# A change to a kernel

A Trainium2 kernel in raw Bass. Each change is traced through the code before it is run; then its result is given, and at the end why.

## The inputs

The reference program's inputs, by name, type and shape:

~~~text
x: float32 [16, 128, 128]
cond_1024: float32 [16, 128]
ctx_768: float32 [16, 128, 96]
L0_xcond_ln1_w: float32 [128]
L0_xcond_ln1_b: float32 [128]
L0_xcond_g1_w: float32 [128, 128]
L0_xcond_g1_b: float32 [128]
L0_xcond_b1_w: float32 [128, 128]
L0_xcond_b1_b: float32 [128]
L0_xcond_ln2_w: float32 [128]
L0_xcond_ln2_b: float32 [128]
L0_xcond_g2_w: float32 [128, 128]
L0_xcond_g2_b: float32 [128]
L0_xcond_b2_w: float32 [128, 128]
L0_xcond_b2_b: float32 [128]
L0_xcond_sa_wq: float32 [128, 1024]
L0_xcond_sa_wkv: float32 [128, 2048]
L0_xcond_sa_wo: float32 [1024, 128]
L0_xcond_sa_bo: float32 [128]
L0_xcond_ca_lnc_w: float32 [96]
L0_xcond_ca_lnc_b: float32 [96]
L0_xcond_ca_wq: float32 [128, 1024]
L0_xcond_ca_wkv: float32 [96, 2048]
L0_xcond_ca_wo: float32 [1024, 128]
L0_xcond_ca_bo: float32 [128]
L0_xcond_ff_w1: float32 [128, 512]
L0_xcond_ff_b1: float32 [512]
L0_xcond_ff_w2: float32 [512, 128]
L0_xcond_ff_b2: float32 [128]
L1_xcond_W_ada: float32 [128, 768]
L1_xcond_b_ada: float32 [768]
L1_xcond_W_qkv: float32 [128, 384]
L1_xcond_b_qkv: float32 [384]
L1_xcond_W_proj: float32 [128, 128]
L1_xcond_b_proj: float32 [128]
L1_xcond_W_ctx: float32 [96, 128]
L1_xcond_b_ctx: float32 [128]
L1_xcond_W_q: float32 [128, 128]
L1_xcond_W_k: float32 [128, 128]
L1_xcond_W_v: float32 [128, 128]
L1_xcond_W_out: float32 [128, 128]
L1_xcond_b_out: float32 [128]
L1_xcond_W_fc1: float32 [128, 512]
L1_xcond_b_fc1: float32 [512]
L1_xcond_W_fc2: float32 [512, 128]
L1_xcond_b_fc2: float32 [128]
L2_xcond_n1_w: float32 [128, 256]
L2_xcond_n1_b: float32 [256]
L2_xcond_n2_w: float32 [128, 256]
L2_xcond_n2_b: float32 [256]
L2_xcond_n3_w: float32 [128, 256]
L2_xcond_n3_b: float32 [256]
L2_xcond_q1: float32 [128, 1024]
L2_xcond_k1: float32 [128, 1024]
L2_xcond_v1: float32 [128, 1024]
L2_xcond_o1_w: float32 [1024, 128]
L2_xcond_o1_b: float32 [128]
L2_xcond_q2: float32 [128, 1024]
L2_xcond_k2: float32 [96, 1024]
L2_xcond_v2: float32 [96, 1024]
L2_xcond_o2_w: float32 [1024, 128]
L2_xcond_o2_b: float32 [128]
L2_xcond_ff_w1: float32 [128, 1024]
L2_xcond_ff_b1: float32 [1024]
L2_xcond_ff_w2: float32 [512, 128]
L2_xcond_ff_b2: float32 [128]
L3_xcond_adaln_w: float32 [1152, 128]
L3_xcond_adaln_b: float32 [1152]
L3_xcond_qn_w: float32 [8]
L3_xcond_qn_b: float32 [8]
L3_xcond_kn_w: float32 [8]
L3_xcond_kn_b: float32 [8]
L3_xcond_ca_in_w: float32 [384, 128]
L3_xcond_ca_in_b: float32 [384]
L3_xcond_ca_out_w: float32 [128, 128]
L3_xcond_ca_out_b: float32 [128]
L3_xcond_cond_w: float32 [128, 96]
L3_xcond_cond_b: float32 [128]
L3_xcond_w1: float32 [512, 128]
L3_xcond_w3: float32 [512, 128]
L3_xcond_w2: float32 [128, 512]
~~~

## The kernel

This version passes the check below. Parts that the changes do not touch are left out, as marked.

~~~python
import concourse.bass as bass
from concourse import mybir
from contextlib import ExitStack
import numpy as np
S, N, D, CD = 16, 128, 128, 96
H, DH, HD = 16, 64, 8
MID = H * DH
PAIRS = S // 2
BANKS, BANK = 8, 512
T4 = 4
KIND = ["rope", "rope", "ff", "small", "small", "ff", "flat", "flat", "ff", "small", "small", "ff"]
CROSS = [False, True, False] * 4
LAST = len(KIND) - 1
EPS = [1e-5] * 3 + [1e-6] * 3 + [1e-5] * 3 + [1e-6] * 3
EPS_CTX = 1e-5
EPS_HEAD = 1e-6
MODPAIR = [0, 0, 1, 2, 3, 4, 5, 6, 7, 8, 9, 10]
NMOD = 11
L3_SELF, L3_CROSS, L3_FF = 9, 10, 11
L2_FF = 8
VEC = {n: i for i, n in enumerate(
    ["ln1_w", "ln1_b", "ln2_w", "ln2_b"]
# ... lines 23 to 25 left out
ROW = {n: i for i, n in enumerate(
    ["o0", "o1", "o2", "o3", "o4", "o5", "o6", "o7", "o8", "o10", "bv1", "bv3", "g0", "g1", "g2"])}
OUT_ROW = ["o0", "o1", "o2", "o3", "o4", "o5", "o6", "o7", "o8", None, "o10", None]
# ... lines 29 to 33 left out
NCONST = _c
RING = 6
HOP = 0.2
TABLE_LOAD = 1.3
LEAD = 7.5
PE, DVE, ACTE, POOL = "TensorE", "VectorE", "ScalarE", "GpSimd"
def steps_of(b, par):
    k = KIND[b]
    out = []
    def add(engine, step, cost, *after):
        out.append(((engine, step, b, par), cost, [a if len(a) == 4 else (*a, b, par) for a in after]))
    add(DVE, "stats", 0.75 if b else 1.5, *([(DVE, "sum", b - 1, par)] if b else []))
    add(POOL, "power", 0.4 if b else 0.8, (DVE, "stats"))
    add(DVE, "norm", 0.3, (POOL, "power"))
    add(PE, "T", 0.15, (DVE, "norm"))
    add(DVE, "T", 0.25, (PE, "T"))
    if k in ("rope", "flat"):
        source = (DVE, "T")
        if k == "rope" and CROSS[b]:
# ... lines 53 to 63 left out
                add(DVE, n, 0.6, (PE, n))
        for i in range(4):
            add(PE, f"VW{i}", 0.9, source, (DVE, "T"))
            add(ACTE, f"VW{i}", 0.55, (PE, f"VW{i}"))
        for i in range(2):
            q = [(ACTE, f"{n}T{i}") if k == "rope" else (DVE, f"{n}{i}") for n in "QK"]
            add(PE, f"S{2 * i}", 1.75, *q)
    elif k == "small":
        if b == L3_SELF:
            add(PE, "HC", 0.25, (DVE, "T"))
            add(DVE, "HC", 0.5, (PE, "HC"))
            add(PE, "VAR", 0.25, (DVE, "HC"))
            add(DVE, "heads", 4.5, (PE, "VAR"))
            add(PE, "G", 0.9, (PE, "T"))
            add(DVE, "G", 0.5, (PE, "G"))
            add(PE, "V", 0.15, (DVE, "T"))
            ready = (DVE, "heads")
        else:
# ... lines 82 to 84 left out
                add(DVE, "C", 0.25, (PE, "C"))
                source = (DVE, "C")
            add(PE, "QK", 0.5, (DVE, "T"), source)
            add(DVE, "QK", 1.2, (PE, "QK"))
            add(PE, "V", 0.25, (DVE, "T"), source)
            ready = (DVE, "QK")
        add(DVE, "V", 0.9, (PE, "V"))
# ... lines 92 to 111 left out
        return out
    for g in range(4):
        s = f"S{g // 2 * 2}" if k != "small" else f"S{g}"
        add(DVE, f"max{g}", 0.65, (PE, s))
        add(ACTE, f"exp{g}", 1.45, (DVE, f"max{g}"))
        add(DVE, f"rcp{g}", 0.12, (ACTE, f"exp{g}"))
        add(POOL, f"prob{g}", 1.05, (DVE, f"rcp{g}"))
        add(PE, f"PT{g}", 0.45, (POOL, f"prob{g}"), *([(PE, ["QT0", "QT1", "KT0", "KT1"][g])] if k == "rope" else []))
        add(DVE, f"PT{g}", 0.65, (PE, f"PT{g}"))
        values = (DVE, "V") if k == "small" else (ACTE, f"VW{g}")
        add(PE, f"MX{g}", 0.45 if k == "small" else 0.9, (DVE, f"PT{g}"), values, *([(PE, f"MX{g - 1}")] if g else []))
    if k == "small":
# ... lines 124 to 129 left out
def units_of(key):
    _, step, b, par = key
    if step[0] == "S" and KIND[b] != "small":
        return [step, f"S{int(step[1]) + 1}"]
    if step[:2] == "MX":
        return ["PV"] if step == "MX0" else []
    return [step]
def unit_read(key):
    engine, step, b, par = key
    if engine in (PE, POOL) or step in ("stats", "norm") or step[:3] in ("max", "rcp"):
        return None
    if step[:3] == "exp":
        return "S" + step[3]
    if step == "heads":
        return "VAR"
    if step == "sum":
        return "D" if KIND[b] == "ff" else "PJ" if KIND[b] == "small" else "PV"
    if engine == ACTE and b == L3_FF:
        return None
    return step
def table_of(key):
    engine, step, b, _ = key
    if engine != ACTE or step[0] not in "eU":
        return None
    return {2: "gelu", 5: "gelu_tanh", 8: "gelu"}.get(b, "exp")
def schedule():
    cost, after, users, way = {}, {}, {}, {}
    for par in range(2):
# ... lines 158 to 163 left out
    def length(key):
        if key not in way:
            way[key] = cost[key] + max([length(u) + HOP for u in users.get(key, [])], default=0)
        return way[key]
# ... lines 168 to 196 left out
        _, key, start, banks = best
        e, _, b, par = key
# ... lines 199 to 214 left out
def is_rope_product(key):
    return key[0] == DVE and KIND[key[2]] == "rope" and key[1] in ("Q0", "Q1", "K0", "K1")
ORDER, BANK_OF = schedule()
UNIT, PER_TURN = {}, [0] * BANKS
# ... lines 219 to 223 left out
SETUP_UNITS = 17
SETUP = [(SETUP_UNITS - b + BANKS - 1) // BANKS for b in range(BANKS)]
def signals_of(engine, step, b):
    if step in ("stats", "power", "norm"):
        return {step: 1 if b else 2}
    if step[:3] in ("max", "rcp"):
        return {step[:3]: 1}
    if engine == POOL:
        return {"prob" if step[0] == "p" else "rotated": 1}
    if engine == DVE and step == "HC":
        return {"squares": 1}
    if step == "heads":
        return {"heads": 1}
    if engine == DVE and step == "V":
        return {"values": 1}
    if engine == ACTE and step == "U0" and b == L3_FF:
        return {"tanh": 1}
    return {}
AT, TOTAL = {}, {}
for _engine in ORDER:
    for _, _step, _b, _par in ORDER[_engine]:
        for _n, _k in signals_of(_engine, _step, _b).items():
            TOTAL[_n] = TOTAL.get(_n, 0) + _k
            AT[_n, _step, _b, _par] = TOTAL[_n]
ROPE = [_key for _key in ORDER[DVE] if is_rope_product(_key)]
DVE_STEPS = 108
WEIGHTS = ["wq0", "wk0", "cq0", "ck0", "f10", "f20",
           "qkv1", "proj1", "ctx1", "cqkv1", "out1", "f11", "f21",
           "wq2", "wk2", "cq2", "ck2", "f12", "f22",
           "gate3", "cond3", "cqkv3", "out3", "f13", "f23"]
LAYER_OF = {n: int(n[-1]) for n in WEIGHTS}
LAYER_COUNT = [sum(l == i for l in LAYER_OF.values()) for i in range(4)]
def tile_of(g, j):
    return DH * (g % 2), T4 * (g // 2) + j
def build(nc, x, ctx, ctx_t, cond_t, vecs, lnc, rows, consts, setup_w, w, out):
    fp32 = mybir.dt.float32
    int32 = mybir.dt.int32
    ALU = mybir.AluOpType
    ACT = mybir.ActivationFunctionType
    AX = mybir.AxisListType.X
    stack = ExitStack()
    with stack:
        def sb(name, *shape):
            return stack.enter_context(nc.sbuf_tensor(name, list(shape), fp32))
        def sem(name):
            return stack.enter_context(nc.semaphore(name))
        W = {n: sb("w_" + n, *a.shape) for n, a in w.items()}
        M = {n: sb("m_" + n, r, H * D) for n, r in (("sa0", D), ("ca0", CD), ("sa2", D), ("ca2", CD))}
        C = sb("consts", 128, NCONST)
        V = sb("vecs", 128, len(VEC))
        LNC = sb("lnc", CD, 2)
        R = sb("rows", 128, len(ROW) * D)
        mod = sb("mod", 128, S, 2 * NMOD)
        condT = sb("condT", 128, S)
        siluT = sb("siluT", 128, S)
# ... lines 279 to 282 left out
        def pair(name, *shape):
            return [sb(f"{name}{p}", *shape) for p in range(2)]
        xin = pair("xin", N, D)
        cin = pair("cin", N, CD)
        ctxT = pair("ctxT", CD, N)
        X = pair("X", N, D)
        xb = pair("xb", N, D)
        gb = pair("gb", N, D)
        xn = pair("xn", N, D)
        cn = pair("cn", N, CD)
        hT = pair("hT", D, N)
        kvT = pair("kvT", D, N)
        modc = pair("modc", 128, 2 * NMOD)
        cb = pair("cb", 128, N)
        gates = pair("gates", N, 3 * D)
        st = pair("st", 128, 2, 6)
        mv = pair("mv", 128, 2, 2)
        ve = pair("ve", 128, 2)
        rstd = pair("rstd", 128, 2)
# ... lines 302 to 307 left out
        VW = pair("VW", N, H * D)
        E = pair("E", N, H, N)
        PT = pair("PT", N, H * N)
# ... lines 311 to 324 left out
        for n, src in setup_w.items():
# ... lines 326 to 334 left out
        ps = stack.enter_context(nc.psum_tensor("ps", [128, BANKS, BANK], fp32))
# ... lines 336 to 340 left out
        x_loaded = [sem(f"x_loaded{p}") for p in range(2)]
# ... lines 342 to 345 left out
        signal = {n: sem(n + "_ready") for n in (
            "stats",
            "power",
            "norm",
            "rotated",
            "max",
# ... lines 352 to 354 left out
            "heads",
            "values",
            "tanh")}
        dve_step = sem("dve_step")
        out_ready = [sem(f"out_ready{p}") for p in range(2)]
        out_done = [sem(f"out_done{p}") for p in range(2)]
        def bank(u, a=0, b=BANK):
            return ps[:, u[0], a:b]
        def c(name):
            return C[:, CONST[name]]
        def v(name):
            return V[:, VEC[name]:VEC[name] + 1]
        def row(name, n=1):
            return R[:, ROW[name] * D:(ROW[name] + n) * D]
        def written(u):
            return SETUP[u[0]] + u[1] + 1
        def vacant(u):
            return SETUP[u[0]] + u[1]
        def latest_first(*units):
            return sorted(units, reverse=True)
        waited = {}
        def fresh(eng, semaphore, count):
            covered = waited.get((eng, semaphore.name), 0) >= count
            if not covered:
                waited[eng, semaphore.name] = count
            return not covered
        block = stack.enter_context(nc.Block())
        @block.sync
        def _(sp):
            def at(dram, i):
                return dram[bass.ds(i, 1)].rearrange("a n d -> (a n) d")
            sp.dma_start(condT[:, :], cond_t).then_inc(small_loaded, 16)
            sp.dma_start(V[:, :], vecs).then_inc(small_loaded, 16)
            sp.dma_start(stage["mod_lin"], setup_w["mod_lin"]).then_inc(setup_loaded["mod"], 16)
            sp.dma_start(stage["mod_silu"], setup_w["mod_silu"]).then_inc(setup_loaded["mod"], 16)
            for n in ("sa0", "ca0", "sa2", "ca2"):
                for k in ("vt_", "wo_"):
                    sp.dma_start(stage[k + n], setup_w[k + n].rearrange("(t p) i -> p t i", t=8))\
                      .then_inc(setup_loaded[n], 16)
                if n == "sa0":
                    sp.dma_start(C[:, :], consts).then_inc(small_loaded, 16)
                    sp.dma_start(LNC[:, :], lnc).then_inc(small_loaded, 16)
                    sp.dma_start(R[:, :], rows.partition_broadcast(128)).then_inc(small_loaded, 16)
                    for p in range(2):
                        sp.dma_start(xin[p][:, :], x[p]).then_inc(x_loaded[p], 16)
                        sp.dma_start(cin[p][:, :], ctx[p]).then_inc(x_loaded[p], 16)
            for n in W:
                sp.dma_start(W[n][:], w[n]).then_inc(layer_loaded[LAYER_OF[n]], 16)
            for p in range(2):
                sp.dma_start(ctxT[p][:, :], ctx_t[p]).then_inc(ctxT_loaded[p], 16)
            with sp.Fori(0, PAIRS - 1) as it:
                read = [sp.snap(it * TOTAL["norm"] + AT["norm", "norm", 0, p]) for p in range(2)]
                stored = sp.snap(it * 16 + 16)
                produced = sp.snap(it + 1)
                this = [it * 2 + p for p in range(2)]
                following = [it * 2 + (2 + p) for p in range(2)]
                for p in range(2):
                    sp.wait_ge(signal["norm"], read[p])
                    sp.dma_start(xin[p][:, :], at(x, following[p])).then_inc(x_loaded[p], 16)
                    sp.dma_start(cin[p][:, :], at(ctx, following[p])).then_inc(x_loaded[p], 16)
                for p in range(2):
                    sp.wait_ge(out_ready[p], produced)
                    sp.dma_start(at(out, this[p]), X[p][:, :]).then_inc(out_done[p], 16)
                for p in range(2):
                    sp.wait_ge(out_done[p], stored)
                    sp.dma_start(ctxT[p][:, :], at(ctx_t, following[p])).then_inc(ctxT_loaded[p], 16)
            for p in range(2):
                sp.wait_ge(out_ready[p], PAIRS)
                sp.dma_start(out[S - 2 + p], X[p][:, :]).then_inc(out_done[p], 16)
            for p in range(2):
                sp.wait_ge(out_done[p], 16 * PAIRS)
        @block.tensor
        def _(pe):
            mm = nc.tensor.matmul
            def set_up():
                pe.wait_ge(small_loaded, 16 * 5)
                pe.wait_ge(setup_loaded["mod"], 32)
                pe.wait_ge(silu_ready, 1)
                lin = silu = 0
                for i in range(22):
                    if i < 4 or 10 <= i < 16:
                        lhs, rhs, lin = stage["mod_lin"][:, lin * D:(lin + 1) * D], condT, lin + 1
                    else:
                        lhs, rhs, silu = stage["mod_silu"][:, silu * D:(silu + 1) * D], siluT, silu + 1
                    last = mm(ps[:, 0, i * S:(i + 1) * S], lhs, rhs[:, :], start=True, stop=True)
                last.then_inc(bank_full[0], 1)
                u = 1
                for n in ("sa0", "ca0", "sa2", "ca2"):
                    pe.wait_ge(setup_loaded[n], 32)
                    rows_ = M[n].shape[0]
                    for g in (0, 2):
                        for i in range(2):
                            if u + i >= BANKS:
                                pe.wait_ge(bank_drained[(u + i) % BANKS], (u + i) // BANKS)
                        for j in range(T4):
                            for i in range(2):
                                p0, t = tile_of(g + i, j)
                                last = mm(ps[0:rows_, (u + i) % BANKS, j * D:(j + 1) * D],
                                          stage["vt_" + n][p0:p0 + DH, t, :], stage["wo_" + n][p0:p0 + DH, t, :],
                                          start=True, stop=True)
                                if j == T4 - 1:
                                    last.then_inc(bank_full[(u + i) % BANKS], 1)
                        u += 2
            def step_of(it, step, b, par):
# ... lines 459 to 463 left out
                    if fresh(pe, bank_drained[unit[0]], vacant(unit)):
                        pe.wait_ge(bank_drained[unit[0]], it * PER_TURN[unit[0]] + vacant(unit))
                if step == "T":
                    count = AT["norm", "norm", b, par] - (1 if b == 0 else 0)
                    if fresh(pe, signal["norm"], count):
                        pe.wait_ge(signal["norm"], it * TOTAL["norm"] + count)
                    nc.tensor.transpose(bank(u, 0, N), xn[par][:, :], c("ident")).then_inc(bank_full[u[0]], 1)
                    if b % 3 == 0 and par == first_par[b]:
                        pe.wait_ge(layer_loaded[b // 3], 16 * LAYER_COUNT[b // 3])
                elif step == "CT":
                    count = AT["norm", "norm", 0, par]
                    if fresh(pe, signal["norm"], count):
                        pe.wait_ge(signal["norm"], it * TOTAL["norm"] + count)
                    nc.tensor.transpose(ps[0:CD, u[0], 0:N], cn[par][:, :], c("ident")).then_inc(bank_full[u[0]], 1)
                elif step == "C":
                    t = UNIT[b - 1, par, "T"]
# ... lines 480 to 484 left out
                elif step == "G":
                    mm(bank(u, 0, 3 * D), cb[par][:, :], W["gate3"][:, :], start=True, stop=True).then_inc(bank_full[u[0]], 1)
                elif step in ("Q0", "Q1", "K0", "K1"):
                    k_of_context = step[0] == "K" and k == "rope" and CROSS[b]
# ... lines 489 to 636 left out
        def _(act):
            def set_up():
                act.wait_ge(small_loaded, 16 * 5)
                nc.scalar.activation(silu_t[:, 0:S], condT[:, :], ACT.Tanh, scale=0.5).then_inc(silu_in, 1)
                u = 1
                for n in ("sa0", "ca0", "sa2", "ca2"):
                    r = M[n].shape[0]
                    for g in range(4):
                        act.wait_ge(bank_full[u % BANKS], u // BANKS + 1)
                        nc.scalar.activation(M[n][:, g * BANK:(g + 1) * BANK], ps[0:r, u % BANKS, :], ACT.Copy)\
                          .then_inc(bank_drained[u % BANKS], 1)
                        u += 1
            def step_of(it, step, b, par):
                if step[:3] == "exp":
                    g = int(step[3])
                    u = UNIT[b, par, f"S{g}"]
                    count = AT["max", f"max{g}", b, par]
                    if fresh(act, signal["max"], count):
                        act.wait_ge(signal["max"], it * TOTAL["max"] + count)
                    for j in range(T4):
                        h = T4 * g + j
                        last = nc.scalar.activation(E[par][:, h, :], bank(u, j * N, (j + 1) * N), ACT.Exp,
                                                    bias=negmax[par][:, h:h + 1],
                                                    accum_out=sums[par][:, h:h + 1])
                    last.then_inc(bank_drained[u[0]], 1)
                    return
                u = UNIT[b, par, step]
                if fresh(act, bank_full[u[0]], written(u)):
                    act.wait_ge(bank_full[u[0]], it * PER_TURN[u[0]] + written(u))
                if step[:2] == "VW":
                    i = int(step[2])
                    nc.scalar.activation(VW[par][:, i * BANK:(i + 1) * BANK], bank(u), ACT.Copy).then_inc(bank_drained[u[0]], 1)
                elif step[:2] in ("QT", "KT"):
                    half = int(step[2])
                    dst = (qT if step[0] == "Q" else kT)[par]
                    nc.scalar.activation(dst[:, T4 * half:T4 * half + T4, :],
                                               bank(u).rearrange("p (t n) -> p t n", t=T4), ACT.Copy).then_inc(bank_drained[u[0]], 1)
                elif b < L2_FF:
                    f, name = (ACT.Gelu, "ff1_0_") if b == 2 else (ACT.Gelu_apprx_tanh, "fc1_")
                    for t in range(T4):
                        last = nc.scalar.activation(hid[par][:, t, :], bank(u, t * N, (t + 1) * N), f,
                                                    bias=v(f"{name}{t}"))
                    last.then_inc(bank_drained[u[0]], 1)
                elif b == L2_FF:
                    for t in range(T4):
                        last = nc.scalar.activation(act_out[par][:, t, :], bank(u, t * N, (t + 1) * N), ACT.Gelu,
                                                    bias=v(f"ff1_2_{T4 + t}"))
                    last.then_inc(bank_drained[u[0]], 1)
                else:
                    nc.scalar.activation(act_out[par], bank(u).rearrange("p (t n) -> p t n", t=T4), ACT.Tanh,
                                         scale=0.5).then_inc(signal["tanh"], 1)
            set_up()
            with act.Fori(0, PAIRS) as it:
                for _, step, b, par in ORDER[ACTE]:
                    step_of(it, step, b, par)
        @block.gpsimd
        def _(pool):
            tt = nc.gpsimd.tensor_tensor
            def step_of(it, step, b, par):
                if step == "power":
                    for k in range(1 if b else 2):
                        count = AT["stats", "stats", b, par] - (0 if b else 1 - k)
                        if fresh(pool, signal["stats"], count):
                            pool.wait_ge(signal["stats"], it * TOTAL["stats"] + count)
                        tt(rstd[par][:, k:k + 1], ve[par][:, k:k + 1], c("neghalf"), ALU.pow)\
                            .then_inc(signal["power"], 1)
                elif step[0] == "R":
                    n = step[1:]
                    m = ROPE.index((DVE, n, b, par))
                    t = UNIT[b, par, n]
                    if fresh(pool, bank_drained[t[0]], written(t)):
                        pool.wait_ge(bank_drained[t[0]], it * PER_TURN[t[0]] + written(t))
                    which, half = "QK".index(n[0]), int(n[1])
                    tt(rot[par][:, which, half * BANK:(half + 1) * BANK],
                       prod[:, m % 2, 0, :], prod[:, m % 2, 1, :], ALU.add).then_inc(signal["rotated"], 1)
                else:
                    g = int(step[4])
                    count = AT["rcp", f"rcp{g}", b, par]
                    if fresh(pool, signal["rcp"], count):
                        pool.wait_ge(signal["rcp"], it * TOTAL["rcp"] + count)
                    e = E[par][:, T4 * g:T4 * g + T4, :]
                    tt(e, e, rinv[par][:, T4 * g:T4 * g + T4].unsqueeze(2).broadcast_to([N, T4, N]),
                       ALU.mult).then_inc(signal["prob"], 1)
            pool.wait_ge(small_loaded, 16 * 5)
            with pool.Fori(0, PAIRS) as it:
                for _, step, b, par in ORDER[POOL]:
                    step_of(it, step, b, par)
        @block.vector
        def _(dve):
            tt, ts = nc.vector.tensor_tensor, nc.vector.tensor_scalar
            steps = [0]
            loop = [None]
            residual = [None, None]
            def step(ins):
                ins.then_inc(dve_step, 1)
                steps[0] += 1
                return steps[0]
            def after(n):
                dve.wait_ge(dve_step, loop[0] * DVE_STEPS + n)
            def set_up():
                n = [0]
                def link(ins):
                    ins.then_inc(setup_step, 1)
                    n[0] += 1
                    dve.wait_ge(setup_step, n[0])
                dve.wait_ge(small_loaded, 16 * 5)
                dve.wait_ge(silu_in, 1)
                link(nc.vector.scalar_tensor_tensor(out=silu_t[:, S:2 * S], in0=silu_t[:, 0:S], scalar=1.0,
                                                    in1=condT[:, :], op0=ALU.add, op1=ALU.mult))
                ts(siluT[:, :], silu_t[:, S:2 * S], 0.5, None, ALU.mult).then_inc(silu_ready, 1)
                link(ts(qn_scaled[:, :], V[:, VEC["qn_w"]:VEC["qn_w"] + 2], float(HD) ** -0.5, None, ALU.mult))
                dve.wait_ge(bank_full[0], 1)
                last = tt(raw[:, :, :], ps[:, 0, 0:22 * S].rearrange("p (i s) -> p i s", s=S),
                          V[:, VEC["raw0"]:VEC["raw0"] + 22].unsqueeze(2).broadcast_to([128, 22, S]), ALU.add)
                last.then_inc(bank_drained[0], 1)
                dve.wait_ge(bank_drained[0], 1)
                for i in range(2):
                    g, s = raw[:, 2 * i, :], raw[:, 2 * i + 1, :]
                    lw, lb = v(f"ln{i + 1}_w"), v(f"ln{i + 1}_b")
                    link(ts(g, g, 1.0, None, ALU.add))
                    ts(mod[:, :, 2 * i], g, lw, None, ALU.mult)
                    link(ts(g, g, lb, None, ALU.mult))
                    link(tt(mod[:, :, 2 * i + 1], g, s, ALU.add))
                for j in range(2, NMOD):
                    scale, shift = (2 * j, 2 * j + 1) if 5 <= j < 8 else (2 * j + 1, 2 * j)
                    ts(mod[:, :, 2 * j], raw[:, scale, :], 1.0, None, ALU.add)
                    last = nc.vector.tensor_copy(mod[:, :, 2 * j + 1], raw[:, shift, :])
                link(last)
            def stats(it, b, par):
                if b == 0:
                    dve.wait_ge(x_loaded[par], it * 32 + 32)
                    nc.vector.tensor_copy(modc[par][:, :],
                                          mod[:, bass.ds(it * 2 + par, 1), :].rearrange("p a m -> p (a m)"))
                    nc.vector.tensor_copy(cb[par][:, :], siluT[:, bass.ds(it * 2 + par, 1)].broadcast_to([128, N]))
                xt = X[par] if b else xin[par]
                todo = [(xt, 0, EPS[b])] + ([(cin[par], 1, EPS_CTX)] if b == 0 else [])
                for src, i, _ in todo:
                    n = step(nc.vector.bn_stats(st[par][:, i, :], src[:, :]))
                after(n)
                if b == L3_CROSS:
                    n = step(tt(gb[par][:, :], gates[par][:, D:2 * D], row(OUT_ROW[b]), ALU.mult))
                elif OUT_ROW[b] is None:
                    n = step(nc.vector.tensor_copy(xb[par][:, :], xt[:, :]))
                else:
                    n = step(tt(xb[par][:, :], xt[:, :], row(OUT_ROW[b]), ALU.add))
                for _, i, _ in todo:
                    m = step(nc.vector.bn_aggr(mv[par][:, i, :], st[par][:, i, :]))
                if b == L3_CROSS:
                    after(n)
                    n = step(tt(xb[par][:, :], xt[:, :], gb[par][:, :], ALU.add))
                residual[par] = n
                after(m)
                for _, i, eps in todo:
                    ts(ve[par][:, i:i + 1], mv[par][:, i, 1:2], eps, None, ALU.add).then_inc(signal["stats"], 1)
            def norm(it, b, par):
                todo = [(X[par] if b else xin[par], xn[par], 0)] + ([(cin[par], cn[par], 1)] if b == 0 else [])
                for src, dst, i in todo:
                    count = AT["power", "power", b, par] - (len(todo) - 1 - i)
                    if fresh(dve, signal["power"], count):
                        dve.wait_ge(signal["power"], it * TOTAL["power"] + count)
                    ts(dst[:, :], src[:, :], mv[par][:, i, 0:1], rstd[par][:, i:i + 1], ALU.subtract, ALU.mult)\
                        .then_inc(signal["norm"], 1)
            def heads(it, b, par):
                u = UNIT[b, par, "VAR"]
                if fresh(dve, bank_full[u[0]], written(u)):
                    dve.wait_ge(bank_full[u[0]], it * PER_TURN[u[0]] + written(u))
                ts(hve[par], bank(u, 0, N), EPS_HEAD, None, ALU.add).then_inc(bank_drained[u[0]], 1)
                if fresh(dve, bank_drained[u[0]], written(u)):
                    dve.wait_ge(bank_drained[u[0]], it * PER_TURN[u[0]] + written(u))
                y, a = hrs[par], hk[par]
                after(step(ts(a.bitcast(int32), hve[par].bitcast(int32), 1, None, ALU.logical_shift_right)))
                after(step(ts(y.bitcast(int32), a.bitcast(int32), -1.0, float(0x5F3759DF), ALU.mult, ALU.add)))
                for _ in range(3):
                    after(step(tt(a, y, y, ALU.mult)))
                    after(step(nc.vector.scalar_tensor_tensor(out=a, in0=a, scalar=-0.5, in1=hve[par],
                                                              op0=ALU.mult, op1=ALU.mult)))
                    after(step(nc.vector.scalar_tensor_tensor(out=y, in0=a, scalar=1.5, in1=y,
                                                              op0=ALU.add, op1=ALU.mult)))
                after(step(tt(hz[par], hc[par], y, ALU.mult)))
                ts(qT[par][:, 0, :], hz[par], qn_scaled[:, 0:1], qn_scaled[:, 1:2], ALU.mult, ALU.add)
                after(step(ts(hk[par], hz[par], v("kn_w"), v("kn_b"), ALU.mult, ALU.add)))
                for j in range(T4):
                    last = ts(kT[par][:, j, :], hk[par], c("rowmask")[:, j:j + 1], None, ALU.mult)
                last.then_inc(signal["heads"], 1)
            def residual_sum(it, b, par):
                k = KIND[b]
                u = UNIT[b, par, "D" if k == "ff" else "PJ" if k == "small" else "PV"]
                if fresh(dve, bank_full[u[0]], written(u)):
                    dve.wait_ge(bank_full[u[0]], it * PER_TURN[u[0]] + written(u))
                after(residual[par])
                if b == 0:
                    dve.wait_ge(ctxT_loaded[par], it * 16 + 16)
                if b < L3_SELF:
                    tt(X[par][:, :], bank(u, 0, D), xb[par][:, :], ALU.add).then_inc(bank_drained[u[0]], 1)
                    if fresh(dve, bank_drained[u[0]], written(u)):
                        dve.wait_ge(bank_drained[u[0]], it * PER_TURN[u[0]] + written(u))
                else:
                    i = b - L3_SELF
                    nc.vector.scalar_tensor_tensor(
                        out=res[par], in0=bank(u, 0, D), scalar=0.5 if b == L3_FF else 1.0,
                        in1=gates[par][:, i * D:(i + 1) * D], op0=ALU.mult, op1=ALU.mult).then_inc(bank_drained[u[0]], 1)
                    if fresh(dve, bank_drained[u[0]], written(u)):
                        dve.wait_ge(bank_drained[u[0]], it * PER_TURN[u[0]] + written(u))
# ... lines 840 to 842 left out
                    else:
                        after(step(ins))
            def read(it, n, b, par):
                k = KIND[b]
                u = UNIT[b, par, n]
# ... lines 848 to 907 left out
                elif n == "HC":
                    nc.vector.tensor_copy(hc[par], bank(u, 0, N)).then_inc(bank_drained[u[0]], 1)
                    if fresh(dve, bank_drained[u[0]], written(u)):
                        dve.wait_ge(bank_drained[u[0]], it * PER_TURN[u[0]] + written(u))
                    tt(hsq[par], hc[par], hc[par], ALU.mult).then_inc(signal["squares"], 1)
                elif n[:2] == "PT":
                    g = int(n[2])
                    nc.vector.tensor_copy(PT[par][:, g * BANK:(g + 1) * BANK], bank(u)).then_inc(bank_drained[u[0]], 1)
                elif n == "PV":
                    nc.vector.tensor_copy(outT[par][:, :], bank(u, 0, N)).then_inc(bank_drained[u[0]], 1)
                elif b == L2_FF:
                    t = UNIT[b, par, "U1"]
# ... lines 920 to 926 left out
                elif n == "U0":
                    nc.vector.scalar_tensor_tensor(
                        out=mid[par].rearrange("p t n -> p (t n)"), in0=act_out[par].rearrange("p t n -> p (t n)"),
                        scalar=1.0, in1=bank(u), op0=ALU.add, op1=ALU.mult).then_inc(bank_drained[u[0]], 1)
                else:
                    t = UNIT[b, par, "U0"]
                    if fresh(dve, bank_drained[t[0]], written(t)):
                        dve.wait_ge(bank_drained[t[0]], it * PER_TURN[t[0]] + written(t))
                    tt(hid[par].rearrange("p t n -> p (t n)"), mid[par].rearrange("p t n -> p (t n)"), bank(u),
                             ALU.mult).then_inc(bank_drained[u[0]], 1)
            def step_of(it, name, b, par):
                if name == "stats":
                    stats(it, b, par)
                elif name == "norm":
                    norm(it, b, par)
                elif name == "heads":
                    heads(it, b, par)
                elif name == "sum":
                    residual_sum(it, b, par)
                elif name[:3] == "max":
                    g = int(name[3])
                    u = UNIT[b, par, f"S{g}"]
                    if fresh(dve, bank_full[u[0]], written(u)):
                        dve.wait_ge(bank_full[u[0]], it * PER_TURN[u[0]] + written(u))
                    nc.vector.tensor_reduce(negmax[par][:, T4 * g:T4 * g + T4],
                                            bank(u).rearrange("p (h m) -> p h m", h=T4), AX, ALU.max,
                                            negate=True).then_inc(signal["max"], 1)
                elif name[:3] == "rcp":
                    g = int(name[3])
                    t = UNIT[b, par, f"S{g}"]
                    if fresh(dve, bank_drained[t[0]], written(t)):
                        dve.wait_ge(bank_drained[t[0]], it * PER_TURN[t[0]] + written(t))
                    hs = slice(T4 * g, T4 * g + T4)
                    nc.vector.reciprocal(rinv[par][:, hs], sums[par][:, hs]).then_inc(signal["rcp"], 1)
                else:
                    read(it, name, b, par)
            set_up()
            with dve.Fori(0, PAIRS) as it:
                loop[0] = it
                for _, name, b, par in ORDER[DVE]:
                    step_of(it, name, b, par)
            assert steps[0] == DVE_STEPS, steps[0]
def constants():
    t = np.zeros((128, NCONST), np.float32)
    p = np.arange(128)
    t[:, CONST["ident"]] = np.eye(128)
    mean8 = (p[:, None] // HD == p[None, :] // HD) / HD
    t[:, CONST["mean8"]] = mean8
    t[:, CONST["center"]] = np.eye(128) - mean8
    member = (p[:, None] // HD) % T4 == np.arange(T4)[None, :]
    t[:, CONST["rowmask"]] = member
    t[:, CONST["colmask"]] = member.T.reshape(1, -1)
    inv = (1.0 / np.float32(10000.0) ** (np.arange(0, DH, 2, dtype=np.float32) / np.float32(DH))).astype(np.float32)
    ang = np.arange(N, dtype=np.float32)[:, None] * inv[None, :]
    cos = np.repeat(np.cos(ang), 2, axis=1)
    sin = np.stack([-np.sin(ang), np.sin(ang)], axis=-1).reshape(N, DH)
    scale = float(DH) ** -0.5
    t[:, CONST["cosk"]], t[:, CONST["sink"]] = cos, sin
    t[:, CONST["cosq"]], t[:, CONST["sinq"]] = cos * scale, sin * scale
    t[:, CONST["neghalf"]] = -0.5
    return t
def laid_out(a):
# ... lines 989 to 993 left out
    t16 = lambda v: np.tile(v, H)
# ... lines 995 to 1025 left out
def kernel(**inputs):
# ... lines 1027 to 1031 left out
    def declare(group, prefix):
        aps = {}
        for name, a in group.items():
            a = np.ascontiguousarray(a)
            arrays[prefix + name] = a
            aps[name] = nc.dram_tensor(prefix + name, a.shape, mybir.dt.from_np(a.dtype), kind="ExternalInput").ap()
        return aps
    m, s, r = declare(main, "in_"), declare(setup_w, "set_"), declare({n: w[n] for n in WEIGHTS}, "res_")
    out = nc.dram_tensor("out_x", (S, N, D), mybir.dt.float32, kind="ExternalOutput").ap()
# ... lines 1041 to 1043 left out
~~~

## The check

Each version is built for the chip and then run in the instruction-level simulator with its race detector on. The run must end, and the outputs must be finite and agree with the reference within bounds. A version can fail by a data race, a semaphore race, a deadlock, NaN or inf, wrong values, a read of memory that it has not written, or a refusal by the build. The simulator fills memory that was never written with NaN and refuses most reads of bytes that still belong to an earlier tile. The race detector takes semaphore waits and drains, with what follows from them, as order. Queue order serves between TensorE's matmuls and transposes, except in the row-tile case below; on another engine it does not order a compute instruction's write after an earlier compute instruction's read, whatever the distance. It also counts as data races, when nothing orders them, two engines on one PSUM bank and 32-partition quadrant, reads included; two matmuls from different row tiles of one tiling mode into one bank and quadrant; and two Pool instructions in which different Q7 cores both read or both write the same 16 partitions, the cores being counted from each operand's start partition. A wait on an engine's compute instruction covers its earlier compute instructions. Most reads of SBUF or PSUM bytes last written under another tensor's name are refused, padding included.

## Change 1, to the kernel above

~~~diff
--- before.py
+++ after.py
@@ -42,11 +42,13 @@
     out = []
     def add(engine, step, cost, *after):
         out.append(((engine, step, b, par), cost, [a if len(a) == 4 else (*a, b, par) for a in after]))
-    add(DVE, "stats", 0.75 if b else 1.5, *([(DVE, "sum", b - 1, par)] if b else []))
-    add(POOL, "power", 0.4 if b else 0.8, (DVE, "stats"))
-    add(DVE, "norm", 0.3, (POOL, "power"))
-    add(PE, "T", 0.15, (DVE, "norm"))
-    add(DVE, "T", 0.25, (PE, "T"))
+    add(DVE, "stats", 0.85 if b else 1.4, (DVE, "sum", b - 1 if b else LAST, par))
+    add(POOL, "power", 0.5 if b else 1.0, (DVE, "stats"))
+    add(DVE, "norm", 0.3 if b else 0.6, (POOL, "power"))
+    if b == 0:
+        add(DVE, "mods", 0.2)
+    add(PE, "T", 0.12, *([(DVE, "norm")] if b else []))
+    add(DVE, "T", 0.32, (PE, "T"), *([] if b else [(DVE, "mods")]))
     if k in ("rope", "flat"):
         source = (DVE, "T")
         if k == "rope" and CROSS[b]:
@@ -64,16 +66,16 @@
                 add(DVE, n, 0.6, (PE, n))
         for i in range(4):
             add(PE, f"VW{i}", 0.9, source, (DVE, "T"))
-            add(ACTE, f"VW{i}", 0.55, (PE, f"VW{i}"))
+            add(ACTE, f"VW{i}", 0.5, (PE, f"VW{i}"))
         for i in range(2):
             q = [(ACTE, f"{n}T{i}") if k == "rope" else (DVE, f"{n}{i}") for n in "QK"]
             add(PE, f"S{2 * i}", 1.75, *q)
     elif k == "small":
         if b == L3_SELF:
             add(PE, "HC", 0.25, (DVE, "T"))
-            add(DVE, "HC", 0.5, (PE, "HC"))
+            add(DVE, "HC", 0.55, (PE, "HC"))
             add(PE, "VAR", 0.25, (DVE, "HC"))
-            add(DVE, "heads", 4.5, (PE, "VAR"))
+            add(DVE, "heads", 5.5, (PE, "VAR"))
             add(PE, "G", 0.9, (PE, "T"))
             add(DVE, "G", 0.5, (PE, "G"))
             add(PE, "V", 0.15, (DVE, "T"))
@@ -85,7 +87,7 @@
                 add(DVE, "C", 0.25, (PE, "C"))
                 source = (DVE, "C")
             add(PE, "QK", 0.5, (DVE, "T"), source)
-            add(DVE, "QK", 1.2, (PE, "QK"))
+            add(DVE, "QK", 1.4, (PE, "QK"))
             add(PE, "V", 0.25, (DVE, "T"), source)
             ready = (DVE, "QK")
         add(DVE, "V", 0.9, (PE, "V"))
@@ -112,12 +114,12 @@
         return out
     for g in range(4):
         s = f"S{g // 2 * 2}" if k != "small" else f"S{g}"
-        add(DVE, f"max{g}", 0.65, (PE, s))
-        add(ACTE, f"exp{g}", 1.45, (DVE, f"max{g}"))
+        add(DVE, f"max{g}", 0.6, (PE, s))
+        add(ACTE, f"exp{g}", 1.4, (DVE, f"max{g}"))
         add(DVE, f"rcp{g}", 0.12, (ACTE, f"exp{g}"))
-        add(POOL, f"prob{g}", 1.05, (DVE, f"rcp{g}"))
+        add(POOL, f"prob{g}", 1.0, (DVE, f"rcp{g}"))
         add(PE, f"PT{g}", 0.45, (POOL, f"prob{g}"), *([(PE, ["QT0", "QT1", "KT0", "KT1"][g])] if k == "rope" else []))
-        add(DVE, f"PT{g}", 0.65, (PE, f"PT{g}"))
+        add(DVE, f"PT{g}", 0.6, (PE, f"PT{g}"))
         values = (DVE, "V") if k == "small" else (ACTE, f"VW{g}")
         add(PE, f"MX{g}", 0.45 if k == "small" else 0.9, (DVE, f"PT{g}"), values, *([(PE, f"MX{g - 1}")] if g else []))
     if k == "small":
@@ -136,7 +138,7 @@
     return [step]
 def unit_read(key):
     engine, step, b, par = key
-    if engine in (PE, POOL) or step in ("stats", "norm") or step[:3] in ("max", "rcp"):
+    if engine in (PE, POOL) or step in ("stats", "norm", "mods") or step[:3] in ("max", "rcp"):
         return None
     if step[:3] == "exp":
         return "S" + step[3]
@@ -225,7 +227,9 @@
 SETUP = [(SETUP_UNITS - b + BANKS - 1) // BANKS for b in range(BANKS)]
 def signals_of(engine, step, b):
     if step in ("stats", "power", "norm"):
-        return {step: 1 if b else 2}
+        return {step: 1} if b else {}
+    if step == "mods":
+        return {}
     if step[:3] in ("max", "rcp"):
         return {step[:3]: 1}
     if engine == POOL:
@@ -246,7 +250,7 @@
             TOTAL[_n] = TOTAL.get(_n, 0) + _k
             AT[_n, _step, _b, _par] = TOTAL[_n]
 ROPE = [_key for _key in ORDER[DVE] if is_rope_product(_key)]
-DVE_STEPS = 108
+DVE_STEPS = 110
 WEIGHTS = ["wq0", "wk0", "cq0", "ck0", "f10", "f20",
            "qkv1", "proj1", "ctx1", "cqkv1", "out1", "f11", "f21",
            "wq2", "wk2", "cq2", "ck2", "f12", "f22",
@@ -355,6 +359,7 @@
             "heads",
             "values",
             "tanh")}
+        first = {n: [sem(f"first_{n}{p}") for p in range(2)] for n in ("stats", "power", "norm")}
         dve_step = sem("dve_step")
         out_ready = [sem(f"out_ready{p}") for p in range(2)]
         out_done = [sem(f"out_done{p}") for p in range(2)]
@@ -403,13 +408,13 @@
             for p in range(2):
                 sp.dma_start(ctxT[p][:, :], ctx_t[p]).then_inc(ctxT_loaded[p], 16)
             with sp.Fori(0, PAIRS - 1) as it:
-                read = [sp.snap(it * TOTAL["norm"] + AT["norm", "norm", 0, p]) for p in range(2)]
+                normed = sp.snap(it * 2 + 2)
                 stored = sp.snap(it * 16 + 16)
                 produced = sp.snap(it + 1)
                 this = [it * 2 + p for p in range(2)]
                 following = [it * 2 + (2 + p) for p in range(2)]
                 for p in range(2):
-                    sp.wait_ge(signal["norm"], read[p])
+                    sp.wait_ge(first["norm"][p], normed)
                     sp.dma_start(xin[p][:, :], at(x, following[p])).then_inc(x_loaded[p], 16)
                     sp.dma_start(cin[p][:, :], at(ctx, following[p])).then_inc(x_loaded[p], 16)
                 for p in range(2):
@@ -418,6 +423,10 @@
                 for p in range(2):
                     sp.wait_ge(out_done[p], stored)
                     sp.dma_start(ctxT[p][:, :], at(ctx_t, following[p])).then_inc(ctxT_loaded[p], 16)
+            for p in range(2):
+                sp.wait_ge(first["norm"][p], 2 * PAIRS)
+                sp.dma_start(xin[p][:, :], x[p]).then_inc(x_loaded[p], 16)
+                sp.dma_start(cin[p][:, :], ctx[p]).then_inc(x_loaded[p], 16)
             for p in range(2):
                 sp.wait_ge(out_ready[p], PAIRS)
                 sp.dma_start(out[S - 2 + p], X[p][:, :]).then_inc(out_done[p], 16)
@@ -464,16 +473,15 @@
                     if fresh(pe, bank_drained[unit[0]], vacant(unit)):
                         pe.wait_ge(bank_drained[unit[0]], it * PER_TURN[unit[0]] + vacant(unit))
                 if step == "T":
-                    count = AT["norm", "norm", b, par] - (1 if b == 0 else 0)
-                    if fresh(pe, signal["norm"], count):
-                        pe.wait_ge(signal["norm"], it * TOTAL["norm"] + count)
+                    if b == 0:
+                        pe.wait_ge(first["norm"][par], it * 2 + 1)
+                    elif fresh(pe, signal["norm"], AT["norm", "norm", b, par]):
+                        pe.wait_ge(signal["norm"], it * TOTAL["norm"] + AT["norm", "norm", b, par])
                     nc.tensor.transpose(bank(u, 0, N), xn[par][:, :], c("ident")).then_inc(bank_full[u[0]], 1)
                     if b % 3 == 0 and par == first_par[b]:
                         pe.wait_ge(layer_loaded[b // 3], 16 * LAYER_COUNT[b // 3])
                 elif step == "CT":
-                    count = AT["norm", "norm", 0, par]
-                    if fresh(pe, signal["norm"], count):
-                        pe.wait_ge(signal["norm"], it * TOTAL["norm"] + count)
+                    pe.wait_ge(first["norm"][par], it * 2 + 2)
                     nc.tensor.transpose(ps[0:CD, u[0], 0:N], cn[par][:, :], c("ident")).then_inc(bank_full[u[0]], 1)
                 elif step == "C":
                     t = UNIT[b - 1, par, "T"]
@@ -692,14 +700,18 @@
         @block.gpsimd
         def _(pool):
             tt = nc.gpsimd.tensor_tensor
+            def first_power(turn, par):
+                for k in range(2):
+                    pool.wait_ge(first["stats"][par], turn * 2 + (k + 1))
+                    tt(rstd[par][:, k:k + 1], ve[par][:, k:k + 1], c("neghalf"), ALU.pow)\
+                        .then_inc(first["power"][par], 1)
             def step_of(it, step, b, par):
-                if step == "power":
-                    for k in range(1 if b else 2):
-                        count = AT["stats", "stats", b, par] - (0 if b else 1 - k)
-                        if fresh(pool, signal["stats"], count):
-                            pool.wait_ge(signal["stats"], it * TOTAL["stats"] + count)
-                        tt(rstd[par][:, k:k + 1], ve[par][:, k:k + 1], c("neghalf"), ALU.pow)\
-                            .then_inc(signal["power"], 1)
+                if step == "power" and b == 0:
+                    first_power(it + 1, par)
+                elif step == "power":
+                    if fresh(pool, signal["stats"], AT["stats", "stats", b, par]):
+                        pool.wait_ge(signal["stats"], it * TOTAL["stats"] + AT["stats", "stats", b, par])
+                    tt(rstd[par][:, 0:1], ve[par][:, 0:1], c("neghalf"), ALU.pow).then_inc(signal["power"], 1)
                 elif step[0] == "R":
                     n = step[1:]
                     m = ROPE.index((DVE, n, b, par))
@@ -718,6 +730,8 @@
                     tt(e, e, rinv[par][:, T4 * g:T4 * g + T4].unsqueeze(2).broadcast_to([N, T4, N]),
                        ALU.mult).then_inc(signal["prob"], 1)
             pool.wait_ge(small_loaded, 16 * 5)
+            for par in range(2):
+                first_power(0, par)
             with pool.Fori(0, PAIRS) as it:
                 for _, step, b, par in ORDER[POOL]:
                     step_of(it, step, b, par)
@@ -725,8 +739,7 @@
         def _(dve):
             tt, ts = nc.vector.tensor_tensor, nc.vector.tensor_scalar
             steps = [0]
-            loop = [None]
-            residual = [None, None]
+            loop = [0]
             def step(ins):
                 ins.then_inc(dve_step, 1)
                 steps[0] += 1
@@ -762,40 +775,46 @@
                     ts(mod[:, :, 2 * j], raw[:, scale, :], 1.0, None, ALU.add)
                     last = nc.vector.tensor_copy(mod[:, :, 2 * j + 1], raw[:, shift, :])
                 link(last)
+            def mods(it, par):
+                nc.vector.tensor_copy(cb[par][:, :], siluT[:, bass.ds(it * 2 + par, 1)].broadcast_to([128, N]))
+                after(step(nc.vector.tensor_copy(
+                    modc[par][:, :], mod[:, bass.ds(it * 2 + par, 1), :].rearrange("p a m -> p (a m)"))))
+            def first_stats(turn, par):
+                dve.wait_ge(x_loaded[par], turn * 32 + 32)
+                for i, src in enumerate((xin, cin)):
+                    n = step(nc.vector.bn_stats(st[par][:, i, :], src[par][:, :]))
+                after(n)
+                step(tt(xb[par][:, :], xin[par][:, :], row(OUT_ROW[0]), ALU.add))
+                for i in range(2):
+                    n = step(nc.vector.bn_aggr(mv[par][:, i, :], st[par][:, i, :]))
+                after(n)
+                for i, eps in enumerate((EPS[0], EPS_CTX)):
+                    ts(ve[par][:, i:i + 1], mv[par][:, i, 1:2], eps, None, ALU.add).then_inc(first["stats"][par], 1)
+            def first_norm(turn, par):
+                for i, (src, dst) in enumerate(((xin, xn), (cin, cn))):
+                    dve.wait_ge(first["power"][par], turn * 2 + (i + 1))
+                    ts(dst[par][:, :], src[par][:, :], mv[par][:, i, 0:1], rstd[par][:, i:i + 1],
+                       ALU.subtract, ALU.mult).then_inc(first["norm"][par], 1)
             def stats(it, b, par):
-                if b == 0:
-                    dve.wait_ge(x_loaded[par], it * 32 + 32)
-                    nc.vector.tensor_copy(modc[par][:, :],
-                                          mod[:, bass.ds(it * 2 + par, 1), :].rearrange("p a m -> p (a m)"))
-                    nc.vector.tensor_copy(cb[par][:, :], siluT[:, bass.ds(it * 2 + par, 1)].broadcast_to([128, N]))
-                xt = X[par] if b else xin[par]
-                todo = [(xt, 0, EPS[b])] + ([(cin[par], 1, EPS_CTX)] if b == 0 else [])
-                for src, i, _ in todo:
-                    n = step(nc.vector.bn_stats(st[par][:, i, :], src[:, :]))
+                xt = X[par]
+                after(step(nc.vector.bn_stats(st[par][:, 0, :], xt[:, :])))
+                if b == L3_CROSS:
+                    gated = step(tt(gb[par][:, :], gates[par][:, D:2 * D], row(OUT_ROW[b]), ALU.mult))
+                elif OUT_ROW[b] is None:
+                    step(nc.vector.tensor_copy(xb[par][:, :], xt[:, :]))
+                else:
+                    step(tt(xb[par][:, :], xt[:, :], row(OUT_ROW[b]), ALU.add))
+                n = step(nc.vector.bn_aggr(mv[par][:, 0, :], st[par][:, 0, :]))
+                if b == L3_CROSS:
+                    after(gated)
+                    n = step(tt(xb[par][:, :], xt[:, :], gb[par][:, :], ALU.add))
                 after(n)
-                if b == L3_CROSS:
-                    n = step(tt(gb[par][:, :], gates[par][:, D:2 * D], row(OUT_ROW[b]), ALU.mult))
-                elif OUT_ROW[b] is None:
-                    n = step(nc.vector.tensor_copy(xb[par][:, :], xt[:, :]))
-                else:
-                    n = step(tt(xb[par][:, :], xt[:, :], row(OUT_ROW[b]), ALU.add))
-                for _, i, _ in todo:
-                    m = step(nc.vector.bn_aggr(mv[par][:, i, :], st[par][:, i, :]))
-                if b == L3_CROSS:
-                    after(n)
-                    n = step(tt(xb[par][:, :], xt[:, :], gb[par][:, :], ALU.add))
-                residual[par] = n
-                after(m)
-                for _, i, eps in todo:
-                    ts(ve[par][:, i:i + 1], mv[par][:, i, 1:2], eps, None, ALU.add).then_inc(signal["stats"], 1)
+                ts(ve[par][:, 0:1], mv[par][:, 0, 1:2], EPS[b], None, ALU.add).then_inc(signal["stats"], 1)
             def norm(it, b, par):
-                todo = [(X[par] if b else xin[par], xn[par], 0)] + ([(cin[par], cn[par], 1)] if b == 0 else [])
-                for src, dst, i in todo:
-                    count = AT["power", "power", b, par] - (len(todo) - 1 - i)
-                    if fresh(dve, signal["power"], count):
-                        dve.wait_ge(signal["power"], it * TOTAL["power"] + count)
-                    ts(dst[:, :], src[:, :], mv[par][:, i, 0:1], rstd[par][:, i:i + 1], ALU.subtract, ALU.mult)\
-                        .then_inc(signal["norm"], 1)
+                if fresh(dve, signal["power"], AT["power", "power", b, par]):
+                    dve.wait_ge(signal["power"], it * TOTAL["power"] + AT["power", "power", b, par])
+                ts(xn[par][:, :], X[par][:, :], mv[par][:, 0, 0:1], rstd[par][:, 0:1], ALU.subtract, ALU.mult)\
+                    .then_inc(signal["norm"], 1)
             def heads(it, b, par):
                 u = UNIT[b, par, "VAR"]
                 if fresh(dve, bank_full[u[0]], written(u)):
@@ -823,7 +842,6 @@
                 u = UNIT[b, par, "D" if k == "ff" else "PJ" if k == "small" else "PV"]
                 if fresh(dve, bank_full[u[0]], written(u)):
                     dve.wait_ge(bank_full[u[0]], it * PER_TURN[u[0]] + written(u))
-                after(residual[par])
                 if b == 0:
                     dve.wait_ge(ctxT_loaded[par], it * 16 + 16)
                 if b < L3_SELF:
@@ -935,10 +953,16 @@
                     tt(hid[par].rearrange("p t n -> p (t n)"), mid[par].rearrange("p t n -> p (t n)"), bank(u),
                              ALU.mult).then_inc(bank_drained[u[0]], 1)
             def step_of(it, name, b, par):
-                if name == "stats":
+                if name == "stats" and b == 0:
+                    first_stats(it + 1, par)
+                elif name == "stats":
                     stats(it, b, par)
+                elif name == "norm" and b == 0:
+                    first_norm(it + 1, par)
                 elif name == "norm":
                     norm(it, b, par)
+                elif name == "mods":
+                    mods(it, par)
                 elif name == "heads":
                     heads(it, b, par)
                 elif name == "sum":
@@ -961,11 +985,15 @@
                 else:
                     read(it, name, b, par)
             set_up()
+            for par in range(2):
+                first_stats(0, par)
+                first_norm(0, par)
+            before_loop = steps[0]
             with dve.Fori(0, PAIRS) as it:
                 loop[0] = it
                 for _, name, b, par in ORDER[DVE]:
                     step_of(it, name, b, par)
-            assert steps[0] == DVE_STEPS, steps[0]
+            assert steps[0] - before_loop == DVE_STEPS, steps[0] - before_loop
 def constants():
     t = np.zeros((128, NCONST), np.float32)
     p = np.arange(128)
~~~

### Trace

1. Hunks in order.
   - `steps_of`: "stats" of block 0 now follows `(DVE, "sum", LAST, par)`. "T" of block 0 no longer follows "norm". A "mods" step is added, and DVE "T" of block 0 follows it. Costs change.
   - `unit_read`: "mods" reads no unit.
   - `signals_of`: block 0 adds nothing to stats, power or norm.
   - `DVE_STEPS` goes 108 to 110.
   - Six semaphores `first[...]` are added.
   - SP: waits on `first["norm"]`, plus one extra load of `xin`, `cin` per parity.
   - PE: T of block 0 and CT wait on `first["norm"]`.
   - Pool: `first_power`, with a prologue.
   - DVE: `mods`, `first_stats`, `first_norm`, rewritten `stats` and `norm`, `after(residual[par])` removed, a prologue, and a new assert.

2. Step counter. Old block 0: two bn_stats, one xb, two bn_aggr, so 5 per parity. `first_stats` also makes 5. `mods` adds 1 per parity, so 108 + 2 = 110. The prologue makes 10 steps with `loop[0] = 0`, so its waits are plain 2, 5, 7, 10. In the loop `steps[0]` starts at 10, and `after(n)` waits for `it * 110 + n` with the 10 inside n. The first mods of turn 0 waits for 11; in turn 1 the same line waits for 121 = 10 + 110 + 1. The assert subtracts `before_loop`. The counts agree.

3. `x_loaded`. The first load gives 32. SP trip it brings it to 32(it+2), and trips 0..6 end at 256. The extra load gives 288. DVE waits for `turn * 32 + 32`: prologue 32, turn 0 waits 64, turn 3 waits 160, turn 7 waits 288. Each wait asks for the full count. The next load is issued only after `first["norm"]` reaches 2it+2, so no later DMA can fill an earlier count.

4. Can SP overwrite `xin` early? Trip it waits for `it * 2 + 2`: the second norm of turn it, run in the prologue for it = 0 and in DVE turn it-1 otherwise. That increment sits on the cin norm and covers the earlier xin norm, the xb add and both bn_stats. The tail wait 16 is met by `first_norm(7)`, run in DVE turn 6. No gap.

5. Deadlock around the rotated step? DVE turn it needs `x_loaded` 32(it+2). SP issues that load after finishing trip it-1, which needs `out_ready` = it from turn it-1 and the ctxT issue. Nothing there needs turn it. In turn 7 the extra loads come before the waits on `out_ready` 8, so par 0's `first_stats(8)` is not held by par 1's sum. In the prologue, DVE waits on `first["power"]`; Pool waits only on `small_loaded` and `first["stats"]`, par 0 then par 1, as DVE does. It moves.

6. PE. T of block 0 in turn it waits for 2it+1, CT for 2it+2; DVE supplies these in the prologue or at the end of turn it-1. The old form used `fresh`; the new waits are unconditional. Later norm counts come from `AT` with block 0 contributing nothing, and `norm` increments once for each b > 0. `AT["norm", "norm", 0, par]` no longer exists, and the printed uses (SP, T, CT) are all replaced.

7. Does the new edge sum LAST → stats 0 make a cycle? In the printed lines T of block 0 follows nothing, and DVE T follows PE T and mods. The edges added for CT are in the left-out lines of `steps_of`, so that part is not decided here.

8. WAR on `xb`. Sum 11 reads `xb[par]` in its last add; the handling for LAST is partly left out, and the visible `else` suggests no wait on the step there. Could `first_stats` overwrite `xb` while that add still reads? It issues two bn_stats into `st`, then `after(n)` on the second. That wait covers earlier DVE instructions, the add among them, and only then comes the xb write. Closed by `after(n)`.

9. `st`, `mv`, `ve`, `rstd`. bn_stats writes `st` after block 11's aggr, which was waited for. `mv` was last read by norm 11; sum 11's wait on `bank_full` follows PE work that followed the norm. `ve` was last read by Pool's power 11, which DVE waited for. Pool rewrites `rstd` after a `first["stats"]` increment later than norm 11. Column 1 of each goes only through the first steps, and the waits on `first["power"]` and, for CT, `first["norm"]` separate the turns. Each Pool op uses the same partitions, start 0, for all operands.

10. `xn` and `cn` are now written a turn ahead. The last PE reader of `xn` in turn it is T 11, drained by DVE T 11 long before sum 11. `cn` is read by CT, whose result DVE must take from its bank before block 1 can finish. Both writes follow sum 11 of the same parity. No overwrite of live data.

11. `mods`. It writes `cb`, then `modc`, and waits on the modc step, covering both. `mod` and `siluT` are complete by the linked waits of `set_up`. Old readers: DVE T 11 read `modc`, with sum 11's bank wait behind it; PE G read `cb`, and DVE G waited for its bank. The new reader DVE T 0 comes later in the DVE order. PE G of block 9 runs after T 9, whose norm came after mods on DVE. Ordered although mods has no predecessor edge, since it stays within its turn.

12. Removed `after(residual[par])`: what now covers the RAW on `xb`? In ordinary blocks xb is issued before bn_aggr, and `after(n)` waits for the aggr, covering xb. For b = 10, `after(gated)` closes `gb`, then n is the xb step and `after(n)` covers both it and aggr, so `ve` may read `mv`. `first_stats` has xb before its aggrs too. In the prologue it is complete before sum 0. The removed wait was redundant under the new order.

13. X. Sum 0 writes `X[par]` after `ctxT_loaded` it*16+16, which SP issues after `out_done`. That line stays. bn_stats of b ≥ 1 reads X after the drained wait or `after(step(ins))`.

14. End of run. `first_stats(8)`, `first_power(8)` and `first_norm(8)` redo x[0], x[1]: finite, in bounds, unused. DVE waits for the extra DMA. `mods` never gets turn 8, so `mod` is not indexed past S.

15. New costs shift `ORDER` and the banks. Unit counts are derived from them. The left-out parts of `schedule`, `read` and `first_par` cannot be checked. The prologue writes the same buffers the old first turn wrote early; how `stage` is placed is left out.

16. Weighing: no fault was found in the printed lines. The riskiest new access is the early `xb` overwrite right after sum 11, closed by `after(n)` on the bn_stats; next is the dropped residual wait, closed by the final `after(n)` of `stats`. Remaining risk lies in unseen scheduling lines. The forecast is a pass.

Verdict before the run: it passes the check (chance of passing: 87 in 100).

### Result

The version passed the check.

## Why change 1 passed

A near version failed with a data race:

~~~text
RaceCondition: Single-core race (core 0)
READ(modc0) without proper synchronization with prior op WRITE(modc0) which is DVE instruction #49, but this READ is only synchronized with DVE instructions through #46.
Prior Instruction I-3462 : DVE TensorCopy out=[dt.float32@modc0_set:[[22, 128], [1, 22]]] in=[dt.float32@mod_set:R[DVE_tmp_3469][[352, 128], [1, 22]]] 
[cut]
~~~

From that version to this one:

~~~diff
--- before.py
+++ after.py
@@ -251,5 +251,5 @@
             AT[_n, _step, _b, _par] = TOTAL[_n]
 ROPE = [_key for _key in ORDER[DVE] if is_rope_product(_key)]
-DVE_STEPS = 108
+DVE_STEPS = 110
 WEIGHTS = ["wq0", "wk0", "cq0", "ck0", "f10", "f20",
            "qkv1", "proj1", "ctx1", "cqkv1", "out1", "f11", "f21",
@@ -777,7 +777,7 @@
                 link(last)
             def mods(it, par):
-                nc.vector.tensor_copy(modc[par][:, :],
-                                      mod[:, bass.ds(it * 2 + par, 1), :].rearrange("p a m -> p (a m)"))
                 nc.vector.tensor_copy(cb[par][:, :], siluT[:, bass.ds(it * 2 + par, 1)].broadcast_to([128, N]))
+                after(step(nc.vector.tensor_copy(
+                    modc[par][:, :], mod[:, bass.ds(it * 2 + par, 1), :].rearrange("p a m -> p (a m)"))))
             def first_stats(turn, par):
                 dve.wait_ge(x_loaded[par], turn * 32 + 32)
~~~

The easiest place to break was `modc`. Before the change, `stats` of block 0 copied `modc` and `cb`, then issued two `bn_stats` and ran `after(n)`. A wait on a Vector instruction covers earlier ones, so that wait also covered the copies.

The change moves the copies into `mods` and rotates the statistics to the end of the turn, so that cover is gone. This version closes the gap itself: `cb` is copied first, `modc` last, inside `after(step(...))`, and one wait covers both. The two added steps per turn make `DVE_STEPS` 110.

The near version had two bare copies and 108. Its message says that the write of `modc0` by a DVE TensorCopy is DVE instruction #49, while the read is ordered only through #46. The reader's line is cut; it is likely the DVE "T" step of block 0, which `steps_of` places after "mods" but whose body is left out.

The deciding rule is the checker's, shown by the message: queue order alone does not order this read after the write. The Trainium skill's VectorE page agrees: the DRAIN after each instruction does not make a same-engine read-after-write safe, and a small per-partition operand can be read stale.

The trace in hindsight. The forecast was right. Step 11 decided it: `mods` "writes `cb`, then `modc`, and waits on the modc step, covering both". Step 2 recounts correctly: 5 old steps per parity, 5 in `first_stats`, 1 more in `mods`, 108 + 2 = 110. Step 16 ranked `xb` first and left out `modc`, the place where the near version broke. Steps 7, 8, 10, 11 and 15 rest partly on left-out lines: the CT edges, the end of `residual_sum`, the readers in `read`, and the schedule. The pass settles those doubts for this order in the simulator, including the dropped `after(residual[par])`; it settles nothing about the chip. The near version's failure on a chip is not run.

To carry over. When a Vector write is moved away from a block whose later wait happened to cover it, check that a wait or an explicit drain that covers that write (a wait on it, or on a later Vector instruction, will do) still stands before its first Vector reader. Then recount the step constant that scales those waits by loop turn.
